# A change to a kernel

A Trainium2 kernel in raw Bass. Each change is traced through the code before it is run; then its result is given, and at the end why.

## The inputs

From the reference program:

~~~python
kernel_name = 'mk_conv_seq_d2_conv_nhwc768_r4_d220d0'
~~~

The reference program's inputs, by name, type and shape:

~~~text
x: float32 [4, 16, 16, 192]
L0_conv_ln1_g: float32 [192]
L0_conv_ln1_b: float32 [192]
L0_conv_qkv_w: float32 [192, 576]
L0_conv_qkv_b: float32 [576]
L0_conv_proj_w: float32 [192, 192]
L0_conv_proj_b: float32 [192]
L0_conv_rel_pos_h: float32 [27, 16]
L0_conv_rel_pos_w: float32 [27, 16]
L0_conv_ln2_g: float32 [192]
L0_conv_ln2_b: float32 [192]
L0_conv_fc1_w: float32 [192, 768]
L0_conv_fc1_b: float32 [768]
L0_conv_fc2_w: float32 [768, 192]
L0_conv_fc2_b: float32 [192]
L1_conv_w1: float32 [2, 8, 24, 24]
L1_conv_b1: float32 [2, 8, 24]
L1_conv_w2: float32 [2, 8, 24, 24]
L1_conv_b2: float32 [2, 8, 24]
~~~

## The kernel

This version passes the check below. Parts that the changes do not touch are left out, as marked.

~~~python
from contextlib import ExitStack
import concourse.bass as bass
from concourse import mybir
import numpy as np
F32 = mybir.dt.float32
F32R = mybir.dt.float32r
ALU = mybir.AluOpType
ACT = mybir.ActivationFunctionType
AX = mybir.AxisListType
B, H, W, C = 4, 16, 16, 192
NH, HD, WS = 12, 16, 14
MLP = 768
EPS = 1e-6
CF = C // 2
NT = B * H * W // 128
HH = NH // 2
WIN = WS * WS
HWIN = WIN // 2
GC = B * WIN
QB, QR, QN = GC, GC + 128, GC + 256
PADB = (WS - 2) * WS
PADR = WS * (WS - 2) + (WS - 2) * 2
KB, KPB = GC, GC + 112
KR = KPB + PADB
KPR = KR + 128
KN = KPR + PADR
BIG = 1e30
NB = 8
BS = C // NB
SHRINK = 0.01
NW = 9
CAS = C + 1
# ... lines 33 to 49 stand in the diff
                    key(b * WIN + h * WS + w, h, w)
                elif w < WS:
# ... lines 52 to 65 stand in the diff
        for kw in range(WS):
            key(n, kh, kw)
            n += 1
    n = KPR
    for kh in range(WS):
        for kw in range(2, WS):
            key(n, kh, kw)
            n += 1
    for kh in range(2, WS):
        for kw in range(2):
# ... lines 76 to 82 stand in the diff
    tw[:, 0, 1] = np.cos(np.pi * w)
    for j in range(1, 8):
        tw[:, j, 0] = np.cos(2 * np.pi * j * w / W)
        tw[:, j, 1] = np.sin(2 * np.pi * j * w / W)
    fw = np.zeros((8, W, 8, 2, 8))
    for h in range(8):
        fw[h, :, :, :, h] = tw
    kept = [0, 8] + list(range(1, 8))
    flip = np.zeros((8, W, NW, 8))
    for h in range(8):
        for v, f in enumerate(kept):
            flip[h, (-f) % W, v, 7 - h] = 1
    t["fw"] = np.concatenate([fw.reshape(128, 128), flip.reshape(128, NW * 8)], 1)
    c, s, f = np.meshgrid(np.arange(CF), np.arange(2), np.arange(CF), indexing="ij")
    a = 2 * np.pi * ((c * (2 * f + s)) % C) / C
    t["cas"] = np.cos(a) - np.sin(a)
    b, h = np.meshgrid(np.arange(B), np.arange(H), indexing="ij")
    b, h = b.ravel(), h.ravel()
    u = (h + 9) % H
    g = 2 * np.pi * ((b[:, None] * b[None] * 4 + h[:, None] * u[None]) % 16) / 16
    cg, sg = np.cos(g), np.sin(g)
    z = np.zeros((64, 64))
    t["fg"] = np.concatenate([np.block([[cg, z], [z, cg]]), np.block([[-sg, z], [z, -sg]]),
                              np.concatenate([cg, -sg]), np.concatenate([-sg, -cg])], 1)
    cg, sg = cg.T, sg.T
    t["ig"] = np.concatenate([np.block([[cg, z], [z, cg]]), np.block([[-sg, z], [z, -sg]]),
                              np.block([[cg, cg], [-sg, sg]]), np.block([[-sg, -sg], [-cg, cg]])], 1)
    for name, m in (("iw14", 14), ("iw8", 8)):
        iw = np.zeros((NW, m, 8, 2, m))
# ... lines 112 to 114 left out
        t[name] = iw.reshape(NW * m, 16 * m)
    return {n: np.ascontiguousarray(v, np.float32) for n, v in t.items()}
# ... lines 117 to 123 left out
        for key in keys:
# ... lines 125 to 134 left out
    for i, key in enumerate(beside):
# ... lines 136 to 170 left out
def build(nc, a):
    place = bank_order()
    ctx = ExitStack()
    with ctx:
        def sb(name, shape, dt=F32):
            return ctx.enter_context(nc.sbuf_tensor(name, shape, dt))
        def sem(name):
            return ctx.enter_context(nc.semaphore(name))
        bank = [ctx.enter_context(nc.psum_tensor(f"bank{i}", [128, 512], F32)) for i in range(8)]
        bank_full = [sem(f"bank_full{i}") for i in range(8)]
        bank_free = [sem(f"bank_free{i}") for i in range(8)]
        def ps(key):
            return bank[place[key][0]]
# ... lines 184 to 194 left out
        mask6 = sb("mask6", [CF, HH])
# ... lines 196 to 198 left out
        bqkv = sb("bqkv", [CF, 6])
        bk4 = sb("bk4", [CF, 2])
        bv = sb("bv", [128, C])
        pb = sb("pb", [128, C])
        f2b = sb("f2b", [128, C])
        f1b = sb("f1b", [128, 6])
        gelu_warm = sb("gelu_warm", [128, 1])
        f1s = sb("f1s", [128, 6])
        stats = sb("stats", [128, 2, NT, 6])
        mv = sb("mv", [128, 2, NT, 2])
        veps = sb("veps", [128, 2, NT])
        mhalf = sb("mhalf", [128, NT])
        rstd = sb("rstd", [128, 2, NT])
# ... lines 212 to 218 stand in the diff
        w12 = sb("w12", [CF, 2, 2, 2, BS])
        b1c = sb("b1c", [CF, 2, 2])
        b20c = sb("b20c", [CF, 2])
        b2r = sb("b2r", [128, 2, C])
        NOP, NOK = 4, 5
        Q_STEPS = [(0, 0), (0, 1), (0, 2)]
        K_STEPS = [(0, 3), (0, 4), (0, 5)]
        R_STEPS = [(1, 2), (1, 3), (1, 4), (1, 5)]
        W_STEPS = [(NH + 2, 2), (NH + 2, 3), (NH + 2, 4), (NH + 2, 5)]
        B_STEPS = [(NH, 3), (NH + 1, 1), (NH + 1, 3), (NH + 2, 0), (NH + 2, 3)]
# ... lines 229 to 233 left out
        def raw(t):
            return t.bitcast(F32)
        ARENA = 33440
        arena = sb("arena", [128, ARENA])
        with ExitStack() as scores:
            qop = scores.enter_context(nc.sbuf_tensor("qop", [128, NOP, QN], F32R))
            kop = scores.enter_context(nc.sbuf_tensor("kop", [128, NOK, KN], F32R))
        with ExitStack() as mlp:
            h2t = mlp.enter_context(nc.sbuf_tensor("h2t", [CF, 2, 2, 1024], F32R))
        later = sb("later", [128, NOP * QN + NOK * KN])
        def layout(*items, at=0):
            views = []
            for rows, dims, dt in items:
                n = int(np.prod(dims))
                v = arena[0:rows, at:at + n]
# ... lines 249 to 258 left out
        (relc, q2, k2, relw, qf, h1t, vaug, ev, evw) = layout(
            (84, (2, 2, 2, QN), F32R),
            (CF, (2, 2, QN), F32R),
            (CF, (2, 2, KN), F32R),
            (CF, (2, WS, 84), F32),
            (CF, (2, 1024), F32),
            (CF, (2, QN), F32),
            (128, (11, NH, 32), F32),
            (128, (NH, WIN), F32),
            (128, (NH // 2, 128), F32))
        relw_at = 2 * 2 * 2 * QN + 2 * 2 * QN + 2 * 2 * KN
        vaug_at = relw_at + 2 * WS * 84 + 2 * 1024 + 2 * QN
        ev_end = vaug_at + 11 * NH * 32 + NH * WIN + NH // 2 * 128
        pg, = layout((HWIN, (B, 2 * WIN), F32), at=ev_end)
        pwb, pwr = layout(
            (112, (2, 3 * 128), F32),
            (128, (2, 3 * 128), F32), at=vaug_at - 2 * QN)
        xn_at = vaug_at + 11 * NH * 32
        wf1_raw, = layout((CF, (2, MLP), F32))
# ... lines 278 to 284 stand in the diff
            (HWIN, (2, B, C), F32),
            (128, (2, C), F32),
            (HWIN, (2, NH, B), F32),
            (128, (NH, 2), F32), at=gl_at + 6 * 1024)
        ot, x1, x1b, x1n, gl = layout(
            (CF, (2, 1024), F32),
            (128, (NT, C), F32),
            (128, (NT, C), F32),
            (128, (NT, C), F32),
            (128, (6, 1024), F32), at=2 * MLP)
# ... lines 295 to 316 left out
        sm, sc, ss = (arena[0:126, gl_at + i * 5 * C:gl_at + (i + 1) * 5 * C].rearrange("p (t c) -> p t c", t=5)
                      for i in range(3))
        iv = arena[0:CF, gl_at + 15 * C:gl_at + 15 * C + 2048].rearrange("p (f n) -> p f n", f=2)
        half1 = arena[0:CF, gl_at + 15 * C + 2048:gl_at + 15 * C + 2048 + 1024]
        ibq = arena[:, x1_at:x1_at + 8 * CAS].rearrange("p (j c) -> p j c", j=8)
# ... lines 322 to 325 left out
        bqkv_in = sem("bqkv_in")
        weights_in = sem("weights_in")
        rel_in = sem("rel_in")
        wqkv_in = sem("wqkv_in")
        bv_in = sem("bv_in")
        rows_in = sem("rows_in")
        late_in = sem("late_in")
        wf1_in = sem("wf1_in")
        wf1_high = sem("wf1_high")
        wf1_scaled = sem("wf1_scaled")
# ... lines 336 to 343 stand in the diff
        mean_done = sem("mean_done")
        veps_done = sem("veps_done")
        rstd_done = sem("rstd_done")
        xn_done = sem("xn_done")
        k_scaled = sem("k_scaled")
        q_high = sem("q_high")
        k_high = sem("k_high")
        r_high = sem("r_high")
        k_padded = sem("k_padded")
        v_padded = sem("v_padded")
        q_loaded = [sem(f"q_loaded{i}") for i in range(NOP)]
        k_loaded = [sem(f"k_loaded{i}") for i in range(NOK)]
        r_loaded = [sem(f"r_loaded{i}") for i in range(NOP)]
# ... lines 357 to 384 left out
        GROUPS = [(0, 2 * WIN), (2 * WIN, 4 * WIN), (GC, QN)]
        def win(t, piece, b0, nb):
            if piece == "G":
                return t[:, b0 * WIN:(b0 + nb) * WIN].rearrange("p (b h w) -> p b h w", b=nb, h=WS)
            if piece == "B":
                return t[:, QB + b0 * 28:QB + (b0 + nb) * 28].rearrange("p (b h w) -> p b h w", b=nb, h=2)
            return t[:, QR + b0 * 32:QR + (b0 + nb) * 32].rearrange("p (b h w) -> p b h w", b=nb, h=H)
        def nat(t, piece, nb):
            v = t.rearrange("p (b h w) -> p b h w", b=nb, h=H)
            return {"G": v[:, :, 0:WS, 0:WS], "B": v[:, :, WS:H, 0:WS], "R": v[:, :, :, WS:W]}[piece]
        def rel_pieces(axis, part, p, t):
            lo, n = 8 * p, min(8, WS - 8 * p)
            g = t[:, 0:GC].rearrange("p (b h w) -> p b h w", b=B, h=WS)
            bt = t[:, QB:QB + 112].rearrange("p (b h w) -> p b h w", b=B, h=2)
            r = t[:, QR:QN].rearrange("p (b h w) -> p b h w", b=B, h=H)
            s = part.rearrange("p (l b m) -> p l b m", l=8, b=B)
            if axis == 0:
                out = [(s[:, 0:n, :, 0:WS], g[:, :, lo:lo + n].rearrange("p b h w -> p h b w")),
                       (s[:, :, :, WS:W], r[:, :, lo:lo + 8].rearrange("p b h w -> p h b w"))]
                if p == 1:
                    out.append((s[:, 6:8, :, 0:WS], bt.rearrange("p b h w -> p h b w")))
            else:
                out = [(s[:, 0:n, :, 0:WS], g[:, :, :, lo:lo + n].rearrange("p b h w -> p w b h")),
                       (s[:, 0:n, :, WS:H], bt[:, :, :, lo:lo + n].rearrange("p b h w -> p w b h"))]
                if p == 1:
                    out.append((s[:, 6:8], r.rearrange("p b h w -> p w b h")))
            return out
        block = ctx.enter_context(nc.Block())
        @block.sync
# ... lines 414 to 429 stand in the diff
            def load_q(h):
                f, j = h // HH, h % HH
                if h >= NOP:
                    second_product_over(h - NOP)
# ... lines 434 to 440 stand in the diff
                if h >= NOK:
                    second_product_over(h - NOK)
                for g in range(3):
                    sp.wait_ge(*is_read(("k", f, g)))
# ... lines 445 to 451 stand in the diff
                sp.dma_start(raw(qop[126:128, h % NOP, QB:QN]), raw(maxw[:, h % 2])).then_inc(maxw_loaded[h % 2], 16)
            for h in range(NH):
                load_q(h)
                if h == 0:
                    load_k(0)
                if h >= AHEAD:
                    load_maxima(h - AHEAD)
                if h + 1 < NH:
                    load_k(h + 1)
            for h in range(NH - AHEAD, NH):
                load_maxima(h)
            for n in range(4):
                sp.wait_ge(*is_read(("f2", n)))
                sp.dma_start(sd[:, 2 * n:2 * n + 2], y[:, 2 * n:2 * n + 2]).then_inc(y_stored, 16)
            sp.wait_ge(y_stored, 64)
            sw = scratch.rearrange("b h w c -> (b h) w c")
            sp.dma_start(y2[0:64, :, :], sw[:, 0:8, :]).then_inc(y2_in, 16)
            sp.dma_start(y2[64:128, 0, :], sw[:, 8, :]).then_inc(y2_in, 16)
            sp.dma_start(y2[64:128, 1:8, :], sw[:, W - 1:W // 2:-1, :]).then_inc(y2_in, 16)
            od = a["out"].rearrange("b h w c -> (b h) w c")
            for n in range(4):
                sp.wait_ge(*is_read(("ic", n)))
                sp.dma_start(od[:, 2 * n:2 * n + 2, :], res[0:64, 2 * n:2 * n + 2, :]).then_inc(out_stored, 16)
                if n == 0:
                    sp.dma_start(od[:, 8, :], res[64:128, 0, :]).then_inc(out_stored, 16)
                    sp.dma_start(od[:, W - 1, :], res[64:128, 1, :]).then_inc(out_stored, 16)
                else:
                    sp.dma_start(od[:, W - 2 * n:W - 2 * n - 2:-1, :],
                                 res[64:128, 2 * n:2 * n + 2, :]).then_inc(out_stored, 16)
# ... lines 481 to 487 stand in the diff
            for f in range(2):
                nc.gpsimd.memset(raw(relc[:, f, :, :, QB + 112:QR]), 0.0).then_inc(set_up, 1)
            nc.gpsimd.memset(negmax[:], 0.0).then_inc(set_up, 1)
            pool.wait_ge(set_up, 5)
            for i in range(2):
                pool.wait_ge(veps_done, i + 1)
                nc.gpsimd.tensor_tensor(rstd[:, 0, 4 * i:4 * i + 4], veps[:, 0, 4 * i:4 * i + 4],
                                        mhalf[:, 0:4], ALU.pow).then_inc(rstd_done, 1)
            def halves(row):
# ... lines 497 to 507 left out
                    (b1c[:, 0], halves(a["b1"][0])),
                    (b1c[:, 1], halves(a["b1"][1])),
                    (w12[:, 0, 0], a["w1"][0].rearrange("(f n) i o -> (n i) f o", f=2)),
                    (w12[:, 0, 1], a["w1"][1].rearrange("(f n) i o -> (n i) f o", f=2)),
                    (w12[:, 1, 0], a["w2"][0].rearrange("(f n) i o -> (n i) f o", f=2)),
                    (w12[:, 1, 1], a["w2"][1].rearrange("(f n) i o -> (n i) f o", f=2)))
            for dst, src in later_inputs[:12]:
                pool.dma_start(dst, src, allow_slow_non_contiguous=True).then_inc(late_in, 16)
            def pad_k(f):
                pool.wait_ge(*is_read(("k", f, 2)))
# ... lines 518 to 545 stand in the diff
            for dst, name in ((fw, "fw"), (cas, "cas"), (fg, "fg"), (ig, "ig"), (iw14, "iw14"), (iw8, "iw8")):
                pool.dma_start(dst, a[name]).then_inc(tables_in, 16)
            pool.wait_ge(late_in, 15 * 16)
            for t in range(NT):
                nc.gpsimd.tensor_tensor(xt[:, t], xt[:, t], pb[:], ALU.add).then_inc(xpb_done, 1)
            nc.gpsimd.tensor_tensor(wsum[:, 0], w12[:, 1, 0], w12[:, 1, 1], ALU.add).then_inc(wsum_done, 1)
            nc.gpsimd.tensor_tensor(wsum[:, 1], w12[:, 1, 0], w12[:, 1, 1], ALU.subtract).then_inc(wsum_done, 1)
            pool.wait_ge(wsum_done, 2)
            for i in range(2):
                for x in range(2):
                    nc.gpsimd.tensor_tensor(
                        wbd[:, i, x].rearrange("p f (n o) -> p f n o", n=NB // 2),
                        (w12[:, 0, x] if i == 0 else wsum[:, x])[:, :, None].to_broadcast([CF, 2, NB // 2, BS]),
                        half4[:, None, :, None].to_broadcast([CF, 2, NB // 2, BS]), ALU.mult).then_inc(wbd_done, 1)
# ... lines 560 to 562 left out
            for c in range(2):
                pool.wait_ge(wf1_high, 2 * (c + 1))
                nc.gpsimd.tensor_tensor(wf1_raw[:, c], wf1_raw[:, c], ln2[:, c, 0:1].to_broadcast([CF, MLP]),
# ... lines 566 to 571 left out
            for i in range(2):
                pool.wait_ge(veps_done, 3 + i)
                nc.gpsimd.tensor_tensor(rstd[:, 1, 4 * i:4 * i + 4], veps[:, 1, 4 * i:4 * i + 4],
                                        mhalf[:, 0:4], ALU.pow).then_inc(rstd_done, 1)
# ... lines 576 to 584 left out
        def outputs_read(eng, copy, f, bp):
            key = ("oT", f, bp)
            eng.wait_ge(*is_full(key))
            if bp < 2:
                ins = copy(nat(ot[:, f, 512 * bp:512 * bp + 512], "G", 2),
                           ps(key)[0:CF, 0:2 * WIN].rearrange("p (b h w) -> p b h w", b=2, h=WS))
            else:
                copy(nat(ot[:, f], "B", B), ps(key)[0:CF, 0:112].rearrange("p (b h w) -> p b h w", b=B, h=2))
                ins = copy(nat(ot[:, f], "R", B),
                           ps(key)[0:CF, 128:256].rearrange("p (b h w) -> p b h w", b=B, h=H))
# ... lines 595 to 600 left out
        def flipped(copy, n, f):
            src = ps(("fa", n, f))[0:CF, 0:400].rearrange("p (t m) -> p t m", t=2)
            dst = an[:, f].rearrange("p (v g) -> p v g", v=NW)[:, :, 16 * n:16 * n + 16]
            return copy(dst.rearrange("p v (t h) -> p t v h", t=2),
# ... lines 605 to 616 left out
        def ib_read(eng, copy, n):
# ... lines 618 to 620 left out
            copy(interleaved(dst), by_parity(key))
            copy(dst[:, :, C:C + 1], by_parity(key)[:, :, 0, 0:1]).then_inc(emptied(key), 1)
        def k_places(key, f, g, part):
            c0, c1 = GROUPS[g]
            src = ps(key)[0:CF, 0:c1 - c0]
            if g < 2:
                return k2[:, f, part, c0:c1], src
            dst = k2[:, f, part, KB:KB + 2 * (KR - KB)].rearrange("p (g c) -> p g c", g=2)[:, :, 0:128]
            return dst, src.rearrange("p (g c) -> p g c", g=2)
        @block.scalar
        def _(act):
            act.dma_start(ident[:], a["ident"]).then_inc(small_in, 16)
            act.dma_start(ln1[:, :, 0], a["ln1_g"].rearrange("(f p) -> p f", p=CF),
# ... lines 634 to 649 stand in the diff
                act.wait_ge(*is_full(key))
                for src, dst in rel_pieces(axis, ps(key)[0:84, :], p, relc[:, f, axis, 0]):
                    ins = nc.scalar.copy(dst, src)
                ins.then_inc(r_high, 1)
            def q_high_part(f, g):
                key, (c0, c1), bq = ("q", f, g), GROUPS[g], bqkv[:, f:f + 1]
                act.wait_ge(*is_full(key))
                src = ps(key)[0:CF, 0:c1 - c0]
                if g < 2:
                    nc.scalar.activation(nat(qf[:, f, 512 * g:512 * g + 512], "G", 2),
                                         src.rearrange("p (b h w) -> p b h w", b=2, h=WS), ACT.Identity, bias=bq)
                else:
                    nc.scalar.activation(nat(qf[:, f], "B", B),
                                         src[:, 0:112].rearrange("p (b h w) -> p b h w", b=B, h=2),
                                         ACT.Identity, bias=bq)
                    nc.scalar.activation(nat(qf[:, f], "R", B),
                                         src[:, 128:256].rearrange("p (b h w) -> p b h w", b=B, h=H),
                                         ACT.Identity, bias=bq)
                nc.scalar.activation(q2[:, f, 0, c0:c1], src, ACT.Identity, bias=bq).then_inc(q_high, 1)
# ... lines 669 to 679 left out
            for n in range(NH + 3):
                m = n - 2
                for u in range(6):
# ... lines 683 to 710 left out
                    if u == 0 and 1 <= n <= NH:
# ... lines 712 to 717 left out
                        nc.scalar.copy(maxg[:, h % 2], ps(key)[0:16, 0:HWIN])
                        nc.scalar.copy(maxw[:, h % 2], ps(key)[0:4, 128:256]).then_inc(emptied(key), 1)
                    if u == 1 and 0 <= m - 1 < NH:
                        key = ("pvg", m - 1)
                        act.wait_ge(*is_full(key))
                        nc.scalar.copy(ev[:, m - 1], ps(key)[:, 0:WIN]).then_inc(emptied(key), 1)
            nc.scalar.activation(gelu_warm[:], negmax[:, 0, 0:1], ACT.Gelu)
            for bp in (2, 0, 1):
                outputs_read(act, nc.scalar.copy, 0, bp)
            act.wait_ge(*is_full("w2T"))
            nc.scalar.copy(w2t.rearrange("p x f c -> p (x f c)"), ps("w2T")[0:CF, 0:4 * CF]).then_inc(emptied("w2T"), 1)
            act.wait_ge(late_in, 15 * 16)
            def h2_high_part(bp):
                for f in range(2):
                    key = ("mT", bp, f)
                    act.wait_ge(*is_full(key))
                    nc.scalar.copy(h2t[:, 0, f, 512 * bp:512 * bp + 512], ps(key)[0:CF, :]).then_inc(h2_high, 1)
# ... lines 735 to 744 left out
            for n in range(4):
# ... lines 746 to 748 left out
                nc.scalar.copy(dst(half1), src(ps(key)))
                flipped(nc.scalar.copy, n, 1).then_inc(emptied(key), 1)
            for n in range(4):
                key = ("fb", n)
                act.wait_ge(*is_full(key))
                nc.scalar.copy(interleaved(fbp[:, 2 * n:2 * n + 2]), by_parity(key)).then_inc(fb_kept, 1)
            def difference_kept(f, p):
                key, (c0, c1) = ("m1", f, p), ((0, 252), (252, 504), (504, 576))[p]
                act.wait_ge(*is_full(key))
                nc.scalar.copy(od[:, f, c0:c1], ps(key)[0:CF, 256:256 + c1 - c0]).then_inc(od_kept, 1)
# ... lines 759 to 764 left out
            for part, following in zip(parts, parts[1:] + [None]):
                if following:
                    difference_kept(*following)
                mixed(*part)
            for n in range(3):
# ... lines 770 to 772 left out
                nc.scalar.copy(dst(half1), src(ps(key))).then_inc(emptied(key), 1)
            for n in (0, 2):
                ib_read(act, nc.scalar.copy, n)
        @block.vector
        def _(dve):
# ... lines 778 to 789 left out
            nc.vector.memset(vaug[:, :, :, HD:2 * HD], 1.0).then_inc(ones_set, 1)
# ... lines 791 to 795 left out
            for i in range(2):
                dve.wait_ge(rstd_done, i + 1)
                for t in range(4 * i, 4 * i + 4):
                    ins = nc.vector.tensor_scalar(xn[:, t], xt[:, t], mv[:, 0, t, 0:1], rstd[:, 0, t:t + 1],
                                                  ALU.subtract, ALU.mult)
                ins.then_inc(xn_done, 1)
            dve.wait_ge(wqkv_in, 16)
            dve.wait_ge(bqkv_in, 16)
            nc.vector.tensor_scalar(bk4[:], bqkv[:, 2:4], HD ** -0.5, None, ALU.mult).then_inc(k_scaled, 1)
            for f in range(2):
                nc.vector.tensor_scalar(wqkv[:, f, C:2 * C], wqkv[:, f, C:2 * C], HD ** -0.5, None,
                                        ALU.mult).then_inc(k_scaled, 1)
            dve.wait_ge(small_in, 48)
# ... lines 809 to 823 stand in the diff
                key = ("rel", f, axis, p)
                dve.wait_ge(r_high, 4 * f + 2 * axis + p + 1)
                part = ps(key)[0:84, :]
                for (src, low), (_, high) in zip(rel_pieces(axis, part, p, relc[:, f, axis, 1]),
                                                 rel_pieces(axis, part, p, relc[:, f, axis, 0])):
                    ins = nc.vector.tensor_tensor(low, src, high.bitcast(F32), ALU.subtract)
                ins.then_inc(emptied(key), 1)
            def q_low(f, g):
                key, (c0, c1) = ("q", f, g), GROUPS[g]
                dve.wait_ge(q_high, 3 * f + g + 1)
                nc.vector.scalar_tensor_tensor(q2[:, f, 1, c0:c1], ps(key)[0:CF, 0:c1 - c0], bqkv[:, f:f + 1],
                                               q2[:, f, 0, c0:c1].bitcast(F32), ALU.add,
# ... lines 836 to 850 left out
            nc.vector.tensor_copy(vaug[0:96, 10, :, 0:HD],
                                  bv[0:96].rearrange("p (h d) -> p h d", h=NH)).then_inc(v_padded, 1)
            def values(n):
# ... lines 854 to 857 left out
                nc.vector.tensor_tensor(
                    vaug[0:rows, t:t + tiles, :, 0:HD],
                    ps(key)[0:rows, 0:tiles * C].rearrange("p (t h d) -> p t h d", t=tiles, h=NH),
                    bv[0:rows, None].to_broadcast([rows, tiles, C]).rearrange("p t (h d) -> p t h d", h=NH),
                    ALU.add).then_inc(emptied(key), 1)
            recips = [0]
            def over_sums(key, src, rd, dst):
                dve.wait_ge(*is_full(key))
                nc.vector.reciprocal(rd, src[:, :, :, HD]).then_inc(rden_done, 1)
                recips[0] += 1
                dve.wait_ge(rden_done, recips[0])
                nc.vector.tensor_tensor(dst, src[:, :, :, 0:HD], rd[:, :, :, None].to_broadcast(list(dst.shape)),
                                        ALU.mult).then_inc(emptied(key), 1)
            def tokens_g(u, n):
                key = ("eT", u, n)
                over_sums(key, ps(key)[0:HWIN, :].rearrange("p (h b d) -> p h b d", h=4, b=B),
# ... lines 874 to 890 left out
            for n in range(NH + 3):
                for u in range(6):
                    if n < NH:
# ... lines 894 to 897 left out
                        rows, cols, width, at = (HWIN, 2, WIN, 2 * u) if u < 4 else (
                            (128, 1, KR - KB, 8), (128, 1, KN - KR, 9))[u - 4]
# ... lines 900 to 939 left out
            def x1_normalised(i):
                dve.wait_ge(rstd_done, 3 + i)
# ... lines 942 to 1018 left out
            for n in range(3):
# ... lines 1020 to 1023 left out
                nc.vector.tensor_tensor(sm[0:rows, t], ps(key)[0:rows, 0:tiles * C].rearrange("p (t c) -> p t c", t=tiles),
                                        bs[0:rows, None].to_broadcast([rows, tiles, C]), ALU.add).then_inc(emptied(key), 1)
# ... lines 1026 to 1038 left out
            for n in range(4):
                key = ("ic", n)
                dve.wait_ge(*is_full(key))
                nc.vector.scalar_tensor_tensor(res[:, 2 * n:2 * n + 2],
                                               ps(key)[:, 0:2 * C].rearrange("p (t c) -> p t c", t=2),
                                               1.0 / (B * H * W * C), y2[:, 2 * n:2 * n + 2], ALU.mult,
                                               ALU.add).then_inc(emptied(key), 1)
        @block.tensor
        def _(pe):
            mm = nc.tensor.matmul
            pe.wait_ge(small_in, 48)
            for bp in range(2):
                pe.wait_ge(xn_done, bp + 1)
                for f in range(2):
                    key = ("hT", bp, f)
                    for t in range(4):
# ... lines 1055 to 1064 stand in the diff
            def rel(f, axis, p):
                pe.wait_ge(q_high, 3 * (f + 1))
                pe.wait_ge(*is_read(("relp", axis)))
                qb = qf[:, f].rearrange("p (b h w) -> p b h w", b=B, h=H)
                key = ("rel", f, axis, p)
                pe.wait_ge(*is_free(key))
                for i in range(8):
                    r = 8 * p + i
                    rhs = qb[:, :, r, :] if axis == 0 else qb[:, :, :, r]
                    ins = mm(ps(key)[0:84, 64 * i:64 * i + 64], relw[:, axis, r % WS], rhs, start=True, stop=True)
                ins.then_inc(filled(key), 1)
            def values(n):
                key = ("v", n)
                pe.wait_ge(*is_free(key))
                spans = [(HWIN * (2 * n + t), HWIN) for t in range(2)] if n < 4 else [((QB, 112), (QR, 128))[n - 4]]
                for t, (c0, rows) in enumerate(spans):
                    for c in range(2):
                        ins = mm(ps(key)[0:rows, C * t:C * t + C], h1t[:, c, c0:c0 + rows], wqkv[:, c, 2 * C:3 * C],
                                 start=c == 0, stop=c == 1)
                ins.then_inc(filled(key), 1)
            def product(name, f, g):
# ... lines 1086 to 1091 left out
                for c in range(2):
                    ins = mm(ps(key)[0:CF, 0:c1 - c0], wqkv[:, c, C * x + CF * f:C * x + CF * f + CF],
# ... lines 1094 to 1102 left out
            def bias_through_fc1(m):
                if m == 0:
                    pe.wait_ge(wf1_in, 32)
                    pe.wait_ge(late_in, 15 * 16)
                    pe.wait_ge(*is_free("f1c"))
                for c in range(2):
                    ins = mm(ps("f1c")[:, m:m + 1], wf1_raw[:, c, 128 * m:128 * m + 128], ln2[:, c, 1:2],
                             start=c == 0, stop=c == 1)
                if m == 5:
                    ins.then_inc(filled("f1c"), 1)
            def maxima(h):
                o = h % NOP
                for u in range(6):
# ... lines 1116 to 1123 stand in the diff
                            c0 = WIN * u + HWIN * t
                            ins = mm(ps(key)[0:HWIN, WIN * t:WIN * t + WIN], qop[0:126, o, c0:c0 + HWIN],
                                     kop[0:126, h % NOK, WIN * u:WIN * u + WIN], start=True, stop=True)
                    else:
                        q0, k0, k1 = ((QB, KB, KR), (QR, KR, KN))[u - 4]
                        ins = mm(ps(key)[:, 0:k1 - k0], qop[0:126, o, q0:q0 + 128], kop[0:126, h % NOK, k0:k1],
                                 start=True, stop=True)
                    ins.then_inc(filled(key), 1)
                    yield
            def shifted(h):
                o = h % NOP
                for u in range(6):
# ... lines 1136 to 1141 left out
                    if u < 4:
                        chunks = [(WIN * u + HWIN * c, HWIN, WIN * c) for c in range(2)]
                        rhs = qop[:, o, WIN * u:WIN * u + WIN]
                    elif u == 4:
                        chunks = [(KB, 112, 0), (KPB, 84, 128), (KPB + 84, 84, 256)]
                        rhs = qop[:, o, QB:QB + 128]
                    else:
                        chunks = [(KR, 128, 0), (KPR, 96, 128), (KPR + 96, 96, 256)]
                        rhs = qop[:, o, QR:QR + 128]
                    n = rhs.shape[1]
                    for c0, rows, at in chunks:
                        ins = mm(ps(key)[0:rows, at:at + n], kop[:, h % NOK, c0:c0 + rows], rhs, start=True, stop=True)
                    ins.then_inc(filled(key), 1)
                    yield
            def values_g(h, c):
# ... lines 1157 to 1164 left out
                for b in range(B):
                    ins = mm(ps(key)[32 * b:32 * b + 32, 0:WIN], vaug[0:HWIN, 2 * b + c, h],
# ... lines 1167 to 1169 left out
            def values_w(i):
# ... lines 1171 to 1174 left out
                for c in range(3):
                    for e in range(2):
                        for g, (src, own, pad) in enumerate(((pwb, 112, 84), (pwr, 128, 96))):
                            rows, tile = (own, 8 + g) if c == 0 else (pad, 10)
                            q0 = 32 * (2 * e + g)
                            ins = mm(ps(key)[q0:q0 + 32, 0:128], vaug[0:rows, tile, 2 * i + e],
# ... lines 1181 to 1191 left out
                pe.wait_ge(*is_read(("pvg", 4 * n + 3)))
                for i in range(4):
                    ins = nc.tensor.transpose(ps(key)[0:HWIN, 128 * i:128 * i + 128],
                                              ev[:, 4 * n + i, HWIN * u:HWIN * u + HWIN], ident[:])
                ins.then_inc(filled(key), 1)
            def tokens_w(n):
                key, pairs = ("wT", n), (range(0, 4), range(4, 6))[n]
                pe.wait_ge(*is_free(key))
                pe.wait_ge(*is_read(("pvw", pairs[-1])))
                for i, p in enumerate(pairs):
# ... lines 1202 to 1209 stand in the diff
                second = shifted(m) if 0 <= m < NH else None
                for u in range(6):
                    if first:
                        next(first)
                    if (n, u) in Q_STEPS:
                        product("q", 1, Q_STEPS.index((n, u)))
                    if (n, u) in K_STEPS:
                        product("k", 1, K_STEPS.index((n, u)))
                    if (n, u) in R_STEPS:
                        rel(1, *divmod(R_STEPS.index((n, u)), 2))
# ... lines 1220 to 1258 left out
            for n in range(4):
# ... lines 1260 to 1264 left out
                for t in range(2):
                    for c in range(2):
                        ins = mm(ps(key)[:, C * t:C * t + C], ot[:, c, 128 * (2 * n + t):128 * (2 * n + t) + 128],
# ... lines 1268 to 1276 left out
            for f in range(2):
                ins = mm(ps("b2w")[:, CF * f:CF * f + CF], b20c[:, f:f + 1].to_broadcast([CF, 128]), wbd[:, 1, 1, f],
# ... lines 1279 to 1282 left out
            for i in range(4):
                ins = mm(ps("w2p")[0:CF, CF * i:CF * i + CF], w2t[:, i // 2, i % 2], wbd[:, 1, 1, i % 2],
# ... lines 1285 to 1295 left out
            def hidden(n, ms):
                for m in ms:
                    key = ("f1", n, m)
                    pe.wait_ge(*is_free(key))
                    for i, (x, w, c) in enumerate(((0, 0, 0), (0, 1, 0), (0, 0, 1), (0, 1, 1), (1, 0, 0), (1, 0, 1))):
# ... lines 1301 to 1304 left out
                        ins = mm(ps(key)[:, :], wf1[:, w, c, 128 * m:128 * m + 128],
# ... lines 1306 to 1313 left out
            for n in range(4):
# ... lines 1315 to 1318 left out
                for t in range(2):
                    for m in range(6):
                        ins = mm(ps(key)[:, C * t:C * t + C], gl[:, m, 128 * (2 * n + t):128 * (2 * n + t) + 128],
# ... lines 1322 to 1324 left out
            for n in range(4):
                pe.wait_ge(*is_read(("f2", n)))
                for f in (1, 0):
                    key = ("fa", n, f)
                    pe.wait_ge(*is_free(key))
                    for t in range(2):
                        ins = mm(ps(key)[0:CF, 200 * t:200 * t + 200], y[:, 2 * n + t, CF * f:CF * f + CF], fw,
                                 start=True, stop=True)
                    ins.then_inc(filled(key), 1)
            def over_channels(key, n, s, src):
                if s == 0:
                    pe.wait_ge(*is_free(key))
                for t in range(2):
                    j, at = 2 * n + t, C * t + CF * s
                    ins = mm(ps(key)[:, at:at + CF], src[:, s, 128 * j:128 * j + 128], cas[:, s],
# ... lines 1340 to 1348 left out
            for f in range(2):
                for p, js in enumerate((range(0, 7), range(7, 8))):
                    key = ("fc", f, p)
                    pe.wait_ge(*is_free(key))
                    for j in js:
# ... lines 1354 to 1356 left out
                        mm(ps(key)[0:CF, c0:c0 + n], fbp[:, j, CF * f:CF * f + CF], fg[:, at:at + n],
                           start=True, stop=False)
                        ins = mm(ps(key)[0:CF, c0:c0 + n], fbf[:, j, CF * f:CF * f + CF], fg[:, at + n:at + 2 * n],
                                 start=False, stop=True)
                    ins.then_inc(filled(key), 1)
            for p in range(3):
                for f in range(2):
# ... lines 1364 to 1367 left out
                    for x, t in enumerate((dks, dkd)):
# ... lines 1369 to 1373 left out
                        ins = mm(ps(key)[0:CF, 256 * x:256 * x + n], wbd[:, 0, x, f], v, start=True, stop=True)
                    ins.then_inc(filled(key), 1)
            pe.wait_ge(*is_read("w2p"))
            for n in range(3):
# ... lines 1378 to 1380 left out
                for t in range(2 if n < 2 else 1):
                    g0, g1 = 14 * (2 * n + t), min(14 * (2 * n + t) + 14, 64)
                    rows = NW * (g1 - g0)
                    for f in range(2):
                        for x in range(2):
                            lhs = o1[:, x, f, NW * g0:NW * g1]
                            ins = mm(ps(key)[0:rows, C * t + CF * f:C * t + CF * f + CF], lhs, wab[:, x, f],
                                     start=x == 0, stop=x == 1)
                ins.then_inc(filled(key), 1)
            for n in range(3):
                pe.wait_ge(shrunk, n + 1)
                for f in (1, 0):
                    key = ("ia", f, n)
                    pe.wait_ge(*is_free(key))
                    for t in range(2 if n < 2 else 1):
                        rows, tab = (126, iw14) if n < 2 else (72, iw8)
                        w = tab.shape[1]
                        ins = mm(ps(key)[0:CF, w * t:w * t + w], ss[0:rows, 2 * n + t, CF * f:CF * f + CF], tab,
# ... lines 1399 to 1406 left out
            for n in range(4):
# ... lines 1408 to 1410 left out
                for t in range(2):
                    j = 2 * n + t
                    at = 0 if j == 0 else 256
                    mm(ps(key)[:, C * t:C * t + C], ig[:, at:at + 128], ibq[:, j, 0:C], start=True, stop=False)
                    ins = mm(ps(key)[:, C * t:C * t + C], ig[:, at + 128:at + 256], ibq[:, j, C:0:-1],
                             start=False, stop=True)
                ins.then_inc(filled(key), 1)
_INS = {"x": "x", "L0_conv_ln1_g": "ln1_g", "L0_conv_ln1_b": "ln1_b", "L0_conv_qkv_w": "qkv_w",
        "L0_conv_qkv_b": "qkv_b", "L0_conv_proj_w": "proj_w", "L0_conv_proj_b": "proj_b",
        "L0_conv_rel_pos_h": "rel_pos_h", "L0_conv_rel_pos_w": "rel_pos_w", "L0_conv_ln2_g": "ln2_g",
        "L0_conv_ln2_b": "ln2_b", "L0_conv_fc1_w": "fc1_w", "L0_conv_fc1_b": "fc1_b", "L0_conv_fc2_w": "fc2_w",
        "L0_conv_fc2_b": "fc2_b", "L1_conv_w1": "w1", "L1_conv_b1": "b1", "L1_conv_w2": "w2", "L1_conv_b2": "b2"}
def kernel(**inputs):
    import concourse.bacc as bacc
    from concourse.bass_utils import run_bass_kernel_spmd
# ... lines 1426 to 1431 stand in the diff
    aps["scratch"] = nc.dram_tensor("scratch", (B, H, W, C), F32, kind="Internal").ap()
    aps["out"] = nc.dram_tensor("out_dram", (B, H, W, C), F32, kind="ExternalOutput").ap()
    build(nc, aps)
    r = run_bass_kernel_spmd(nc, [arrays], core_ids=[0])
    return r.results[0]["out_dram"]
~~~

## The check

Each version is built for the chip and then run in the instruction-level simulator with its race detector on. The run must end, and the outputs must be finite and agree with the reference within bounds. A version can fail by a data race, a semaphore race, a deadlock, NaN or inf, wrong values, a read of memory that it has not written, or a refusal by the build. The simulator fills memory that was never written with NaN and refuses most reads of bytes that still belong to an earlier tile. The race detector takes semaphore waits and drains, with what follows from them, as order. Queue order serves between TensorE's matmuls and transposes, except in the row-tile case below; on another engine it does not order a compute instruction's write after an earlier compute instruction's read, whatever the distance. It also counts as data races, when nothing orders them, two engines on one PSUM bank and 32-partition quadrant, reads included; two matmuls from different row tiles of one tiling mode into one bank and quadrant; and two Pool instructions in which different Q7 cores both read or both write the same 16 partitions, the cores being counted from each operand's start partition. A wait on an engine's compute instruction covers its earlier compute instructions. Most reads of SBUF or PSUM bytes last written under another tensor's name are refused, padding included.

## Change 1, to the kernel above

~~~diff
--- before.py
+++ after.py
@@ -33,17 +33,17 @@
 def tables():
     t = {}
     t["ident"] = np.eye(128)
-    t["mask6"] = np.repeat(np.eye(HH), HD, axis=0)
+    t["mask6"] = np.tile(np.eye(HH), (HD, 1))
     t["half4"] = 0.5 * np.repeat(np.eye(NB // 2), BS, axis=0)
     q = np.zeros((128, QN))
     k = np.zeros((128, KN))
     def key(col, kh, kw):
         for part in range(2):
-            k[64 + 2 * kh + part, col] = 1
-            k[96 + 2 * kw + part, col] = 1
+            k[64 + 4 * kh + part, col] = 1
+            k[66 + 4 * kw + part, col] = 1
     k[126:128] = 1
     for b in range(B):
-        others = [92 + i for i in range(B) if i != b]
+        others = [120 + i for i in range(B) if i != b]
         for h in range(H):
             for w in range(W):
                 if h < WS and w < WS:
@@ -52,14 +52,14 @@
                     col = b * 28 + (h - WS) * WS + w
                     key(KB + col, h - WS, w)
                     k[others, KB + col] = -BIG
-                    q[92 + b, QB + col] = 1
+                    q[120 + b, QB + col] = 1
                 else:
                     col = b * 32 + h * 2 + w - WS
                     corner = h >= WS
                     key(KR + col, h % WS, w - WS)
                     k[others, KR + col] = -BIG
                     k[124 if corner else 125, KR + col] = -BIG
-                    q[92 + b, QR + col] = 1
+                    q[120 + b, QR + col] = 1
                     q[125 if corner else 124, QR + col] = 1
     n = KPB
     for kh in range(2, WS):
@@ -76,7 +76,7 @@
             key(n, kh, kw)
             k[124, n] = -BIG
             n += 1
-    t["qrows"], t["krows"] = q, k
+    t["qrows"], t["krows"] = q[96:128], k[64:128]
     w = np.arange(W)
     tw = np.zeros((W, 8, 2))
     tw[:, 0, 0] = 1
@@ -212,7 +212,7 @@
         wproj = sb("wproj", [CF, 2, C])
         with ExitStack() as early:
             wqkv = early.enter_context(nc.sbuf_tensor("wqkv", [CF, 2, 3 * C], F32))
-            relpos = early.enter_context(nc.sbuf_tensor("relpos", [2 * WS - 1, 2, HH, HD], F32))
+            relpos = early.enter_context(nc.sbuf_tensor("relpos", [2 * WS - 1, 2, CF], F32))
         wf1 = sb("wf1", [CF, 2, 2, MLP], F32R)
         wf2 = sb("wf2", [128, 6, C])
         half4 = sb("half4", [CF, NB // 2])
@@ -278,7 +278,7 @@
         xn = arena[:, xn_at:xn_at + NT * C].rearrange("p (t c) -> p t c", t=NT)
         rows_at = xn_at + NT * C
         rows_k = arena[64:128, rows_at:rows_at + KN]
-        rows_q = arena[64:128, rows_at + KN:rows_at + KN + QN]
+        rows_q = arena[96:128, rows_at + KN:rows_at + KN + QN]
         x1_at = 2 * MLP + 2 * 1024
         gl_at = x1_at + 3 * NT * C
         on, onw, rden, rdenw = layout(
@@ -336,8 +336,9 @@
         wf1_split = sem("wf1_split")
         h2_high = sem("h2_high")
         tables_in = sem("tables_in")
-        rows_set = sem("rows_set")
-        rows_copied = sem("rows_copied")
+        qrows_set = sem("qrows_set")
+        qrows_copied = sem("qrows_copied")
+        krows_set = [sem(f"krows_set{i}") for i in range(NOK)]
         set_up = sem("set_up")
         ones_set = sem("ones_set")
         stats_done = sem("stats_done")
@@ -414,16 +415,14 @@
         def _(sp):
             for i in range(4):
                 sp.dma_start(xt[:, 2 * i:2 * i + 2], xd[:, 2 * i:2 * i + 2]).then_inc(x_in[i], 16)
-            sp.dma_start(wqkv[:], a["qkv_w"].rearrange("(f p) n -> p f n", f=2)).then_inc(wqkv_in, 16)
-            sp.dma_start(rows_k, a["krows"][64:128, :]).then_inc(rows_in, 16)
-            sp.dma_start(rows_q, a["qrows"][64:128, :]).then_inc(rows_in, 16)
+            sp.dma_start(wqkv[:], a["qkv_w_dj"].rearrange("(f p) n -> p f n", f=2)).then_inc(wqkv_in, 16)
+            sp.dma_start(rows_k, a["krows"]).then_inc(rows_in, 16)
+            sp.dma_start(rows_q, a["qrows"]).then_inc(rows_in, 16)
             sp.dma_start(wproj[:], a["proj_w"].rearrange("(f p) n -> p f n", f=2)).then_inc(weights_in, 16)
             sp.dma_start(wf2[:], a["fc2_w"].rearrange("(m p) n -> p m n", m=6)).then_inc(weights_in, 16)
-            sp.wait_ge(rows_set, 2)
-            for i in range(1, NOK):
-                if i < NOP:
-                    sp.dma_start(raw(qop[64:128, i]), raw(qop[64:128, 0])).then_inc(rows_copied, 16)
-                sp.dma_start(raw(kop[64:128, i]), raw(kop[64:128, 0])).then_inc(rows_copied, 16)
+            sp.wait_ge(qrows_set, 1)
+            src = qop[120:126, None, 0].to_broadcast([6, NOP - 1, QN])
+            sp.dma_start(raw(qop[120:126, 1:NOP]), raw(src)).then_inc(qrows_copied, 16)
             def second_product_over(h):
                 sp.wait_ge(*is_full(("E", h, 4)))
                 sp.wait_ge(*is_full(("E", h, 5)))
@@ -434,7 +433,7 @@
                 for g in range(3):
                     sp.wait_ge(*is_read(("q", f, g)))
                 for part in range(2):
-                    src = q2[HD * j:HD * (j + 1), f, part, None, :].to_broadcast([HD, 2, QN])
+                    src = q2[j:j + HH * (HD - 1) + 1:HH, f, part, None, :].to_broadcast([HD, 2, QN])
                     sp.dma_start(raw(qop[32 * part:32 * part + 32, h % NOP]), raw(src)).then_inc(q_loaded[h % NOP], 16)
             def load_k(h):
                 f, j = h // HH, h % HH
@@ -445,7 +444,7 @@
                 sp.wait_ge(k_padded, 2 * (f + 1))
                 for copy in range(2):
                     sp.dma_start(raw(kop[32 * copy:32 * copy + 32, h % NOK]),
-                                 raw(k2[HD * j:HD * (j + 1), f])).then_inc(k_loaded[h % NOK], 16)
+                                 raw(k2[j:j + HH * (HD - 1) + 1:HH, f])).then_inc(k_loaded[h % NOK], 16)
             def load_maxima(h):
                 sp.wait_ge(*is_read(("mx", h)))
                 sp.dma_start(raw(qop[126:128, h % NOP, 0:GC]), raw(maxg[:, h % 2])).then_inc(maxg_loaded[h % 2], 16)
@@ -481,7 +480,7 @@
             sp.wait_ge(out_stored, 16 * 9)
         @block.gpsimd
         def _(pool):
-            pool.dma_start(bqkv[:], a["qkv_b"].rearrange("(f p) -> p f", p=CF), allow_slow_non_contiguous=True).then_inc(bqkv_in, 16)
+            pool.dma_start(bqkv[:], a["qkv_b_dj"]).then_inc(bqkv_in, 16)
             pool.dma_start(bv[:], a["qkv_b"][2 * C:3 * C].partition_broadcast(128)).then_inc(bv_in, 16)
             nc.gpsimd.memset(mhalf[:], -0.5).then_inc(set_up, 1)
             nc.gpsimd.memset(h1t[:, :, QB + 112:QR], 0.0).then_inc(set_up, 1)
@@ -518,28 +517,37 @@
                 for at, n in ((KPB + 16, PADB - 16), (KPR, PADR)):
                     nc.gpsimd.tensor_copy(k2[:, f, :, at:at + n],
                                           k2[:, f, :, KPB:KPB + 1].to_broadcast([CF, 2, n])).then_inc(k_padded, 1)
+            pool.wait_ge(rows_in, 32)
+            pool.wait_ge(rstd_done, 2)
+            nc.gpsimd.tensor_copy(kop[64:128, 2], rows_k).then_inc(krows_set[2], 1)
+            pool.wait_ge(krows_set[2], 1)
             pad_k(0)
             for f in range(2):
                 for j in range(HH):
                     h = f * HH + j
                     o = h % NOP
-                    if h == 0:
-                        pool.wait_ge(rows_copied, 16 * (NOP + NOK - 2))
                     if h >= NOP:
                         pool.wait_ge(*is_full(("E", h - NOP, 4)))
                         pool.wait_ge(*is_full(("E", h - NOP, 5)))
                     for axis in range(2):
                         for p in range(2):
                             pool.wait_ge(*is_read(("rel", f, axis, p)))
-                        pool.dma_start(raw(qop[64 + 32 * axis:92 + 32 * axis, o]),
-                                       raw(relc[WS * j:WS * (j + 1), f, axis])).then_inc(r_loaded[o], 16)
+                    if h == 0:
+                        pool.wait_ge(qrows_set, 1)
+                    pool.dma_start(raw(qop[64:120, o]),
+                                   raw(relc[j:j + HH * (WS - 1) + 1:HH, f])).then_inc(r_loaded[o], 16)
+                    if h < 2:
+                        pool.wait_ge(k_padded, 2)
+                        pool.wait_ge(krows_set[2 + h], 1)
+                        nc.gpsimd.tensor_copy(kop[64:128, 3 + h], rows_k).then_inc(krows_set[3 + h], 1)
                     if h == NOP - 1:
+                        pool.wait_ge(krows_set[4], 1)
                         pad_k(1)
                     if NOP <= h < NOP + 3:
                         dst, src = later_inputs[12 + h - NOP]
                         pool.dma_start(dst, src, allow_slow_non_contiguous=True).then_inc(late_in, 16)
             for i in range(NOP):
-                pool.wait_ge(r_loaded[i], 32 * len(range(i, HH, NOP)))
+                pool.wait_ge(r_loaded[i], 16 * len(range(i, HH, NOP)))
             pool.wait_ge(*is_full(("E", 9, 0)))
             for c in range(2):
                 pool.dma_start(wf1_raw[:, c], a["fc1_w"][CF * c:CF * c + CF, :]).then_inc(wf1_in, 16)
@@ -634,16 +642,15 @@
                           allow_slow_non_contiguous=True).then_inc(small_in, 16)
             act.dma_start(ln1[:, :, 1], a["ln1_b"].rearrange("(f p) -> p f", p=CF),
                           allow_slow_non_contiguous=True).then_inc(small_in, 16)
-            act.dma_start(relpos[:, 0], a["rel_pos_h"][:, None].to_broadcast([2 * WS - 1, HH, HD])).then_inc(rel_in, 16)
-            act.dma_start(relpos[:, 1], a["rel_pos_w"][:, None].to_broadcast([2 * WS - 1, HH, HD])).then_inc(rel_in, 16)
+            act.dma_start(relpos[:], a["rel_dj"]).then_inc(rel_in, 16)
             act.dma_start(mask6[:], a["mask6"]).then_inc(rel_in, 16)
             act.wait_ge(small_in, 48)
             for bp in range(2):
                 normalised(act, ("hT", bp, 0), 0, bp, lambda dst, src: nc.scalar.activation(
                     dst, src, ACT.Identity, scale=ln1[:, 0, 0:1], bias=ln1[:, 0, 1:2]))
             act.wait_ge(rows_in, 32)
-            nc.scalar.copy(kop[64:128, 0], rows_k).then_inc(rows_set, 1)
-            nc.scalar.copy(qop[64:128, 0], rows_q).then_inc(rows_set, 1)
+            nc.scalar.copy(kop[64:128, 0], rows_k).then_inc(krows_set[0], 1)
+            nc.scalar.copy(qop[96:128, 0], rows_q).then_inc(qrows_set, 1)
             act.wait_ge(k_scaled, 3)
             def rel_high(f, axis, p):
                 key = ("rel", f, axis, p)
@@ -809,15 +816,17 @@
             for bp in range(2):
                 normalised(dve, ("hT", bp, 1), 1, bp, lambda dst, src: nc.vector.tensor_scalar(
                     dst, src, ln1[:, 1, 0:1], ln1[:, 1, 1:2], ALU.mult, ALU.add))
-            dve.wait_ge(rel_in, 48)
+            dve.wait_ge(rows_in, 32)
+            nc.vector.tensor_copy(kop[64:128, 1], rows_k).then_inc(krows_set[1], 1)
+            dve.wait_ge(rel_in, 32)
             for ax in range(2):
                 key = ("relp", ax)
                 dve.wait_ge(*is_full(key))
                 src = ps(key)[0:CF, :]
                 src = bass.AP(tensor=src.tensor, offset=src.offset + WS - 1,
-                              ap=[list(src.ap[0]), [1, WS], [0, HH], [-1, WS]])
-                nc.vector.tensor_tensor(relw[:, ax].rearrange("p r (j k) -> p r j k", j=HH), src,
-                                        mask6[:, None, :, None].to_broadcast([CF, WS, HH, WS]),
+                              ap=[list(src.ap[0]), [1, WS], [-1, WS], [0, HH]])
+                nc.vector.tensor_tensor(relw[:, ax].rearrange("p r (k j) -> p r k j", j=HH), src,
+                                        mask6[:, None, None, :].to_broadcast([CF, WS, WS, HH]),
                                         ALU.mult).then_inc(emptied(key), 1)
             dve.wait_ge(k_scaled, 3)
             def rel_low(f, axis, p):
@@ -1055,10 +1064,10 @@
                         ins = nc.tensor.transpose(ps(key)[0:CF, 128 * t:128 * t + 128],
                                                   xn[:, 4 * bp + t, CF * f:CF * f + CF], ident[:])
                     ins.then_inc(filled(key), 1)
-            pe.wait_ge(rel_in, 48)
+            pe.wait_ge(rel_in, 32)
             for ax in range(2):
                 key = ("relp", ax)
-                mm(ps(key)[0:CF, 0:2 * WS - 1], relpos[:, ax].rearrange("p j d -> p (j d)"),
+                mm(ps(key)[0:CF, 0:2 * WS - 1], relpos[:, ax],
                    ident[0:2 * WS - 1, 0:2 * WS - 1], start=True, stop=True).then_inc(filled(key), 1)
             pe.wait_ge(wqkv_in, 16)
             pe.wait_ge(set_up, 2)
@@ -1116,8 +1125,9 @@
                     key = ("S", h, u)
                     if u == 0:
                         pe.wait_ge(q_loaded[o], 32 * (h // NOP + 1))
-                        pe.wait_ge(r_loaded[o], 32 * (h // NOP + 1))
+                        pe.wait_ge(r_loaded[o], 16 * (h // NOP + 1))
                         pe.wait_ge(k_loaded[h % NOK], 32 * (h // NOK + 1))
+                        pe.wait_ge(krows_set[h % NOK], 1)
                     pe.wait_ge(*is_free(key))
                     if u < 4:
                         for t in range(2):
@@ -1202,8 +1212,7 @@
                     ins = nc.tensor.transpose(ps(key)[:, 128 * i:128 * i + 128], evw[:, p], ident[:])
                 ins.then_inc(filled(key), 1)
             pe.wait_ge(v_padded, 1)
-            pe.wait_ge(rows_set, 2)
-            pe.wait_ge(rows_copied, 16 * (NOP + NOK - 2))
+            pe.wait_ge(qrows_copied, 16)
             for n in range(NH + 3):
                 m = n - 2
                 first = maxima(n) if n < NH else None
@@ -1426,6 +1435,11 @@
     nc = bacc.Bacc("TRN2", target_bir_lowering=False, num_devices=1)
     arrays, aps = {}, {}
     given = {short: np.ascontiguousarray(inputs[name]) for name, short in _INS.items()}
+    def by_dim(v):
+        return np.ascontiguousarray(v.reshape(*v.shape[:-1], 6, HH, HD).swapaxes(-1, -2).reshape(v.shape))
+    given["qkv_w_dj"] = np.concatenate([by_dim(given["qkv_w"])[:, :2 * C], given["qkv_w"][:, 2 * C:]], 1)
+    given["qkv_b_dj"] = np.ascontiguousarray(by_dim(given["qkv_b"]).reshape(6, CF).T)
+    given["rel_dj"] = np.stack([np.repeat(given[n], HH, axis=1) for n in ("rel_pos_h", "rel_pos_w")], 1)
     for name, v in {**given, **tables()}.items():
         arrays[f"in_{name}"] = v
         aps[name] = nc.dram_tensor(f"in_{name}", v.shape, mybir.dt.from_np(v.dtype), kind="ExternalInput").ap()
~~~

### Trace

1. The hunks, in order.
   - `tables()`: `mask6` becomes a tile. Key rows move to 64+4kh+part and 66+4kw+part. Batch rows move from 92+i to 120+i. `qrows` is cut to 32 rows and `krows` to 64.
   - `relpos` becomes [27, 2, 96], and `rows_q` moves to partitions 96:128.
   - `rows_set` and `rows_copied` give way to `qrows_set`, `qrows_copied` and five `krows_set`.
   - SP: new `qkv_w_dj` load, one broadcast DMA for rows 120:126, and partition-strided sources of step 6 for q and k.
   - Pool: `qkv_b_dj`, three copies of `rows_k`, one rel DMA per head instead of two, and `r_loaded` counted by 16.
   - ACT: one `rel_dj` load and new semaphores.
   - DVE: a copy into `kop` slot 1, and `relw` ordered (k j).
   - PE: the changed waits and `relpos[:, ax]`.
   - Host: `by_dim` and the three derived inputs.

2. Does the channel order agree? `by_dim` reshapes to (6, 6, 16) and swaps, so each 96-channel block holds channel 6d+j. `[:, :2 * C]` keeps that for q and k only. V stays original, and `bv` is read from the unchanged `qkv_b`. `reshape(6, CF).T` gives bias column x for block x, so `bqkv[:, 2:4]` is the k bias. `np.repeat(..., HH, axis=1)` also places dim d at 6d+j. `np.tile(np.eye(HH), (HD, 1))` has row 6d+j equal to e_j. All four agree.

3. `relw`: offset 13, steps [1,14], [-1,14], [0,6]. The element at (r, k, j) is relpos[r-k+13] times mask[c, j]. Before, the same r-k+13 stood with j outside k. The output has 14·14·6 elements on both sides, and row 6k+j of the rel result is head j, key k. The operands keep three free dims and one PSUM input.

4. Heads gathered by DMA. `relc[j:j + HH * (WS - 1) + 1:HH, f]` is j, j+6, ..., j+78; for j=5 the last is 83 of 84. Its shape [14, 2, 2, 1040] fills `qop[64:120]`, 56 rows, so row 64+4k+2axis+part. The key table sets 64+4kh+part (axis 0) and 66+4kw+part (axis 1), ending at 119. They match. For q, j=5 ends at 95 of 96; row 32·part+2d+copy. For k, row 32·copy+2d+part. The hi/lo products pair over all four cases as before. The partition step is in dim 0 of the source; the Trainium skill's DMA warning concerns partition steps in later dims, and neither source has one.

5. Are all constant rows present? Rows 120+i carry the batch mask, 124 and 125 the corner, 126:128 the ones. Slot 0 gets `qop[96:128, 0]` from ACT. Slots 1 to 3 get rows 120:126 from `src = qop[120:126, None, 0].to_broadcast([6, NOP - 1, QN])`, the full 1040 columns. Rows 64:120 come from `relc` in every slot, and 126:128 from `load_maxima` (0:GC and QB:QN, with QB = GC). `maxima` reads only 0:126. Nothing is unwritten. No 92-based row is left in the printed table code.

6. Slot 0 overlap: ACT writes rows 96:128 and the rel DMA of h=0 writes 64:120. `if h == 0: pool.wait_ge(qrows_set, 1)` stands before that DMA. SP waits `qrows_set` before its broadcast, whose source rows 120:126 of slot 0 are never rewritten. PE waits `qrows_copied` 16, which follows `qrows_set`. The later SP writes to 126:128 follow SP's own wait on `qrows_set`.

7. `kop` rows 64:128: slot 0 ACT, slot 1 DVE, slots 2, 3, 4 Pool. PE waits `krows_set[h % NOK]` at u == 0 of each head; heads 5 and up reuse slots whose constant rows stay. The loads touch rows 0:64 only, so no writer collides.

8. `rows_k` is now read late, by Pool at h=0 and h=1. What overwrites it? Relative to xn_at, `rows_k` is 1536 to 2920 (KN = 1384) and `rows_q` 2920 to 3960. `ev` takes 0 to 2352, `evw` 2352 to 3120, `pg` 3120 to 4688.
   - `pg` meets only `rows_q`, read by ACT before `qrows_set`, hence before PE's loop.
   - `ev` reaches 1536 in head 7 (1372 to 1568), long after n=4.
   - `evw` pair 0 is at 2352, inside `rows_k`. Its product needs heads 0 and 1. `shifted(1)` runs at n=3, up to u=5, so its last exponentials suit n=4 at the earliest. There `next(first)` at u=0 has already waited `krows_set[4]`. The call of `values_w` is left out, but this dependence on E(1,5) holds from the printed steps.
   - `xn` ends at 1536 and does not meet it.

9. Pool neighbours. A copy starting at partition 64 uses cores 0 to 3 there, whereas an operand starting at 0 reaches partition 64 with core 4. So each change of start partition needs a wait or an explicit drain where two different cores then both read, or both write, the same 16 partitions. The first copy follows `set_up` 5 and `rstd_done` 2. `pad_k(0)` follows `krows_set[2]`. The h=0 copy follows `k_padded` 2, which both pad copies raise. The h=1 copy follows `krows_set[3]`. `pad_k(1)` follows `krows_set[4]`. Every boundary has a completion wait, as the Trainium skill's GPSIMD reference requires for Q7 cores.

10. Semaphore values. `rel_in` now has two DMAs, 32, as both DVE and PE wait. `r_loaded`: one DMA per head, PE waits 16·(h//4+1). Pool waits 32, 32, 16, 16 for f=0 heads {0,4}, {1,5}, {2}, {3}. Could head 6 fill slot 2 partly? It is issued only after E(2) is full, for which PE had waited 16, so the count is clean.

11. Can a cycle form? Pool's first copy needs `rows_in` from SP, issued without waits. `pad_k(0)` needs k products, before PE's loop. PE n=3 needs Pool's h=0 copy, n=4 its h=1 copy; both need only f=0 rel results. `pad_k(1)` at h=3 needs k f=1, produced at n=0, and the rel DMA of h=3 is issued first. DVE's wait on `rows_in` precedes the relw work and depends on SP only. No cycle appears.

12. Legality and space. The new copies start at partition 64 (64 rows) or 96 (32 rows), SBUF to SBUF, F32 into F32R tensors as ACT did. `relpos` keeps 192 floats per partition. Five more semaphores are small beside the 256 on the core, of which some are reserved, though the total cannot be formed. The original `qkv_w` and rel tables remain as unused inputs; no rule is stated against them.

13. Weighing: no fault found. The riskiest access is Pool's late read of `rows_k` against `evw`, closed by `pe.wait_ge(krows_set[h % NOK], 1)` at n=4. Next are Q7 core overlaps, closed by the waits of step 9. Residual doubt lies with left-out lines and strided-partition DMA support. The forecast is a pass.

Verdict before the run: it passes the check (chance of passing: 87 in 100).

### Result

The version passed the check. It also gave the right result on a Trainium2 chip.

## Why change 1 passed

A near version failed with a data race:

~~~text
RaceCondition: Serialization hazard (Pool instruction with Q7 core 4 reading SBUF partitions 64-79 then Pool instruction with Q7 core 0 reading SBUF partitions 64-79): the earlier instruction is Pool instruction #14 and engine Pool is only synchronized with Pool instructions through #11 when the current instruction issues; two Q7 cores both reading, or both writing, the same 16 SBUF partitions at the same time can corrupt data and hang the Pool engine (seen on trn2 hardware). Make the Pool engine wait for the earlier instruction's completion before it issues the current one.
Earlier instruction:
[cut]
~~~

From that version to this one:

~~~diff
--- before.py
+++ after.py
@@ -519,5 +519,7 @@
                                           k2[:, f, :, KPB:KPB + 1].to_broadcast([CF, 2, n])).then_inc(k_padded, 1)
             pool.wait_ge(rows_in, 32)
+            pool.wait_ge(rstd_done, 2)
             nc.gpsimd.tensor_copy(kop[64:128, 2], rows_k).then_inc(krows_set[2], 1)
+            pool.wait_ge(krows_set[2], 1)
             pad_k(0)
             for f in range(2):
@@ -536,6 +538,9 @@
                                    raw(relc[j:j + HH * (WS - 1) + 1:HH, f])).then_inc(r_loaded[o], 16)
                     if h < 2:
+                        pool.wait_ge(k_padded, 2)
+                        pool.wait_ge(krows_set[2 + h], 1)
                         nc.gpsimd.tensor_copy(kop[64:128, 3 + h], rows_k).then_inc(krows_set[3 + h], 1)
                     if h == NOP - 1:
+                        pool.wait_ge(krows_set[4], 1)
                         pad_k(1)
                     if NOP <= h < NOP + 3:
~~~

The place most easily broken is the new Pool copies of `rows_k`, whose operand starts at partition 64, placed among Pool instructions whose operands start at partition 0. Q7 cores are counted from the operand's start. So the copy reads partitions 64-79 with core 0, while the `ALU.pow` instructions on `veps` and `pad_k` on `k2` read them with core 4. Queue order does not keep these cores apart.

The message states the deciding rule: two Q7 cores both reading, or both writing, the same 16 partitions need a completion wait between the instructions. The near version's message has core 4 reading, then core 0 reading, with Pool synchronized only through #11 while the earlier instruction is #14. The message does not name the code lines. The pair is likely the last `pow` and the copy into `kop[64:128, 2]`, since that copy then followed only `rows_in`, a DMA semaphore.

`pool.wait_ge(rstd_done, 2)` closes that pair. `pool.wait_ge(krows_set[2], 1)` guards the change back to start 0 in `pad_k(0)`. In the loop, `pool.wait_ge(k_padded, 2)` and the wait on `krows_set[4]` guard the remaining changes. The wait on `krows_set[2 + h]` guards no change of start: at h=0 it is already met, and at h=1 it stands between two copies that both start at 64. Removing any one of them alone: not run.

The trace in hindsight. The forecast was right. Step 9 decided it: it found the start-partition hazard and the wait at each change of start.

Step 9's "as the Trainium skill's GPSIMD reference requires" is false. That page requires a wait when a core reads partitions that another core wrote; the read-read rule is in the check and the message.

Step 11's "both need only f=0 rel results" is false. The h=0 and h=1 copies also wait for `k_padded` 2 and for `krows_set[2]` or `krows_set[3]`, and at h=0 `qrows_set`. No cycle follows.

Step 8's timing of `evw` rested on the left-out call of `values_w`. The pass found no race there. It also settles the strided DMA sources and the semaphore total.

To carry over. When a Pool compute instruction with a different start partition is put between others, work out for each neighbour which Q7 core reads or writes each group of 16 partitions. Require a wait that covers the earlier Pool instruction's completion, or an explicit drain, wherever two different cores both read, or both write, one group.
